# A change to a kernel

A Trainium2 kernel in raw Bass. Each change is traced through the code before it is run; then its result is given, and at the end why.

## The inputs

From the reference program:

~~~python
kernel_name = 'mk_xattn_ffn_d1_seqx_r4_f2c84f'
~~~

The reference program's inputs, by name, type and shape:

~~~text
x: float32 [1, 2048, 256]
ctx_768: float32 [1, 1601, 192]
L0_xattn_Wq: float32 [256, 1024]
L0_xattn_Wk: float32 [192, 1024]
L0_xattn_Wv: float32 [192, 1024]
L0_xattn_Wo: float32 [1024, 256]
L0_xattn_bo: float32 [256]
L0_ffn_router_w: float32 [8, 256]
L0_ffn_w1: float32 [8, 256, 1024]
L0_ffn_b1: float32 [8, 1024]
L0_ffn_w2: float32 [8, 1024, 256]
L0_ffn_b2: float32 [8, 256]
~~~

## The kernel

This version passes the check below. Parts that the changes do not touch are left out, as marked.

~~~python
from contextlib import ExitStack
import concourse.bass as bass
from concourse import mybir
ALU = mybir.AluOpType
ACT = mybir.ActivationFunctionType
AX = mybir.AxisListType
F32 = mybir.dt.float32
F32R = mybir.dt.float32r
BF16 = mybir.dt.bfloat16
I32 = mybir.dt.int32
U32 = mybir.dt.uint32
P = 128
EPS = 1e-5
def raw(ap):
    return ap.bitcast(F32)
class Shapes:
    def __init__(self, x, ctx, wq, router_w, w1):
        self.NT, self.D = x.shape[1], x.shape[2]
        self.NK, self.DC = ctx.shape[1], ctx.shape[2]
        self.DI = wq.shape[1]
        self.DH = 64
        self.H = self.DI // self.DH
        self.TT = self.NT // P
        self.KT = -(-self.NK // P)
        self.NKP = self.KT * P
        self.LAST = self.NK - (self.KT - 1) * P
        self.KD = self.D // P
        self.NP = self.H // 2
        self.QC = 512
# ... lines 30 to 35 stand in the diff
        self.MT += self.MT % 2
        self.QT = self.QC // P
        assert self.QT * self.MT <= self.MC and self.DC == P + P // 2
        self.E, self.HID = router_w.shape[0], w1.shape[2]
        self.HT = self.HID // P
        self.CAP = int(self.NT * 2.0 / self.E) + 1
def refine_rstd(dve, var, rstd, tmp, done, count):
    dve.tensor_tensor(tmp, rstd, rstd, ALU.mult).then_inc(done, 1)
    dve.wait_ge(done, count + 1)
    dve.scalar_tensor_tensor(out=tmp, in0=var, scalar=EPS, in1=tmp, op0=ALU.add, op1=ALU.mult).then_inc(done, 1)
    dve.wait_ge(done, count + 2)
    dve.tensor_scalar(tmp, tmp, -0.5, 1.5, ALU.mult, ALU.add).then_inc(done, 1)
    dve.wait_ge(done, count + 3)
    dve.tensor_tensor(rstd, rstd, tmp, ALU.mult).then_inc(done, 1)
    dve.wait_ge(done, count + 4)
def rows_of(hd):
    return slice(hd * (P // 2), (hd + 1) * (P // 2))
MJOBS = 13
ROUGH_LEAD = 2
def rough_scores(S, G, pe, bank, b, hd, c, j):
# ... lines 56 to 65 stand in the diff
    part = G.mx_part[:, hd * S.QT:(hd + 1) * S.QT, :]
    if j < MJOBS - 1:
        dve.tensor_reduce(part[:, j // S.MF, j % S.MF:j % S.MF + 1], bank[:, 0:S.MC], AX.X, ALU.max).then_inc(G.rough_used[hd], 1)
    else:
        dve.tensor_reduce(part[:, :, S.MF], bank[:, 0:S.QT * S.MT].rearrange("p (t k) -> p t k", k=S.MT), AX.X,
                          ALU.max).then_inc(G.rough_used[hd], 1)
def phase_prologue(nc, S, A, G, sem):
    with ExitStack() as ctx:
        def sb(name, shape, dt=F32):
            return ctx.enter_context(nc.sbuf_tensor(name, shape, dt))
        TT, KT, KD, LAST = S.TT, S.KT, S.KD, S.LAST
# ... lines 77 to 82 left out
        nt = sb("ln1_nt", [P, TT])
        eps = sb("ln1_eps", [P, 1])
# ... lines 85 to 91 stand in the diff
        v_slot = [c_in[:].rearrange("p t c -> p (t c)")[:, i * S.DI:(i + 1) * S.DI] for i in range(VS)]
        s_c, s_cz = sem("p_c_loaded"), sem("p_c_padded")
# ... lines 94 to 106 stand in the diff
        ct = [("c", range(4 * g, min(4 * g + 4, KT)), k) for g in range(-(-KT // 4)) for k in range(2)]
        tjobs = ct + xt
# ... lines 109 to 117 left out
        vjobs = [(kt, half) for kt in range(KT) for half in range(2)]
        LOADS = (48, 16, 48)
        NPJ = 4
        def width(n):
            return S.KC if n < NPJ else S.QC
        def proj_before(j):
            return {len(ct): (0, 1), len(ct) + 4: (2, 3)}.get(j, ())
        def rough_after(j):
            first = len(vjobs) - MJOBS - ROUGH_LEAD
# ... lines 127 to 134 stand in the diff
                sp.dma_start(c_in[:, 0:KT - 1, 0:S.DC],
                             A["ctx"][0, 0:(KT - 1) * P, :].rearrange("(t p) d -> p t d", p=P)).then_inc(s_c, 16)
# ... lines 137 to 147 left out
                for g in range(4):
                    t = slice(g * TT // 4, (g + 1) * TT // 4)
                    sp.dma_start(x_in[:, t, :], A["x"][0].rearrange("(t p) d -> p t d", p=P)[:, t, :]).then_inc(s_x[g], 16)
                sp.dma_start(w_in[1][:], A["wq"].rearrange("(k p) n -> p k n", p=P)).then_inc(s_w[1], 16)
                sp.wait_ge(s_wlo, 1)
                load_split(2, "wv")
                def store_weight(n, scr):
                    sp.wait_ge(s_whi, n + 1)
                    sp.wait_ge(s_wlo, n + 1)
# ... lines 157 to 163 stand in the diff
                    sp.dma_start(G.v_scr[:, kt, :], v_slot[kt % VS]).then_inc(s_vst[kt % VS], 16)
                store_weight(0, G.wk_scr)
                for kt in range(KT):
# ... lines 167 to 173 stand in the diff
            def _(pool):
                pool.memset(ident[:], 0.0).then_inc(s_id, 1)
# ... lines 176 to 185 left out
                pool.memset(raw(G.m_rows[:]), 0.0).then_inc(s_rows, 1)
                pool.memset(raw(G.ones_row[:]), 0.0).then_inc(s_rows, 1)
                pool.wait_ge(s_rows, 2)
                for hd in range(2):
                    pool.memset(raw(G.ones_row[hd * HP:hd * HP + 1, :]), 1.0).then_inc(s_rows, 1)
                    pool.wait_ge(s_rows, 3 + hd)
                for n in range(3):
# ... lines 193 to 198 stand in the diff
                dve.memset(eps[:], EPS).then_inc(s_eps, 1)
                def weight_hi(n):
                    dve.wait_ge(s_w[n], LOADS[n])
                    dve.tensor_copy(w_hi[n], w_in[n][:]).then_inc(s_whi, 1)
                def lo(j):
                    hi_t, lo_t, r0, n = targets(tjobs[j])
                    dve.wait_ge(s_ps, j + 1)
                    dve.wait_ge(s_hi, j + 1)
                    src = hi_t if r0 == 0 else G.c2[HP:P, tjobs[j][1][0] * P:(tjobs[j][1][-1] + 1) * P]
# ... lines 208 to 214 stand in the diff
                        weight_hi(0)
                for t in range(TT):
# ... lines 217 to 227 left out
                for t in range(TT):
                    dve.tensor_scalar(x_in[:, t, :], x_in[:, t, :], mv[:, t, 0:1], rstd[:, t:t + 1],
                                      ALU.subtract, ALU.mult).then_inc(s_xn, 1)
# ... lines 231 to 237 left out
                def rough(job):
                    for j in rough_after(job):
                        for hd in range(2):
                            dve.wait_ge(G.rough_ready[hd], j + 1)
                            rough_max(S, G, dve, ps[hd], hd, j)
                for kt in range(KT):
                    rough(2 * kt)
                    dve.wait_ge(s_v, 2 * kt + 2)
                    if kt >= VS:
                        dve.wait_ge(s_vst[kt % VS], 16 * (kt // VS))
                    dve.tensor_copy(v_slot[kt % VS][:, 512:1024], ps[4 + (2 * kt + 1) % 4][:]).then_inc(s_vev[1], 1)
                    rough(2 * kt + 1)
            @block.scalar
            def _(act):
                def hi(j):
                    hi_t, lo_t, r0, n = targets(tjobs[j])
                    act.wait_ge(s_ps, j + 1)
                    act.activation(hi_t, ps[j % 4][:, 0:n], ACT.Copy).then_inc(s_hi, 1)
                def proj_hi(n):
                    act.wait_ge(s_proj, n + 1)
                    act.activation(stage(n, 0), ps[4 + n % 4][:, 0:width(n)], ACT.Copy).then_inc(s_sthi, 1)
                for j in range(len(ct)):
                    hi(j)
# ... lines 261 to 263 left out
                for j in range(len(ct), NTJ):
                    for n in proj_before(j):
                        proj_hi(n)
                    hi(j)
# ... lines 268 to 273 stand in the diff
                    act.activation(v_slot[kt % VS][:, 0:512], ps[4 + (2 * kt) % 4][:], ACT.Copy).then_inc(s_vev[0], 1)
            @block.tensor
            def _(pe):
                def product(bank, terms):
                    for i, (a, b) in enumerate(terms):
                        last = pe.matmul(bank, a, b, start=(i == 0), stop=(i == len(terms) - 1))
                    return last
                def proj(n):
                    if n >= NPJ:
                        pe.wait_ge(s_stlo, n - NPJ + 1)
                    if n < NPJ:
                        hi, lo, cols = w_hi[0], w_lo[0], slice(n * S.KC, (n + 1) * S.KC)
                        terms = [(hi[:, 0, 0:P], G.c1_hi[:, cols]), (hi[:, 0, 0:P], G.c1_lo[:, cols]), (lo[:, 0, 0:P], G.c1_hi[:, cols]),
                                 (hi[:, 1, 0:P], G.c2[:, cols]), (lo[:, 1, 0:P], G.c2[:, cols])]
                    else:
                        hi, lo, cols = w_hi[1], w_lo[1], slice((n - NPJ) * S.QC, (n - NPJ + 1) * S.QC)
                        terms = [(w[:, k, 0:P], xt[:, k, cols]) for w, xt in ((hi, G.xt_hi), (hi, G.xt_lo), (lo, G.xt_hi))
                                 for k in range(KD)]
                    product(ps[4 + n % 4][:, 0:width(n)], terms).then_inc(s_proj, 1)
                pe.wait_ge(s_id, 2)
                pe.wait_ge(s_c, 64)
                for j, (src, tiles, k) in enumerate(tjobs):
                    if j == len(ct):
                        pe.wait_ge(s_lo, len(ct))
                        pe.wait_ge(s_whi, 1)
                        pe.wait_ge(s_wlo, 1)
# ... lines 300 to 310 left out
                pe.wait_ge(s_whi, 2)
                pe.wait_ge(s_wlo, 2)
                for n in range(NPJ, 2 * NPJ):
                    proj(n)
                pe.wait_ge(s_whi, 3)
                pe.wait_ge(s_wlo, 3)
                for j, (kt, half) in enumerate(vjobs):
                    if j < 4:
                        pe.wait_ge(s_stlo, NPJ + j + 1)
                    else:
                        pe.wait_ge(s_vev[half], kt - 1)
                    keys = slice(kt * P, (kt + 1) * P)
                    cols = slice(half * 512, half * 512 + 512)
# ... lines 324 to 326 left out
                    for r in rough_after(j):
                        for hd in range(2):
                            if r == 0:
                                pe.wait_ge(s_stlo, 2 * NPJ)
                            else:
                                pe.wait_ge(G.rough_used[hd], r)
                            rough_scores(S, G, pe, ps[hd], 0, hd, 0, r)
UNITS = 4
LAG = 2
RING = 4
DVE_TILES = (2, 3, 7, 12)
# ... lines 338 to 343 stand in the diff
PROJ_JOBS = len(PROJ_PLACES)
def wait_for(eng, s, count):
    if not (isinstance(count, int) and count <= 0):
        eng.wait_ge(s, count)
def tile_summed(t):
    tiles = DVE_TILES if t in DVE_TILES else POOL_TILES
    return t in DVE_TILES, max(tiles.index(t), 1)
def rough_job(u, s, last):
    ahead = 1 if s < MJOBS - MAHEAD else 2
    if last and u + ahead >= UNITS:
        return None
    return (s + MAHEAD) % MJOBS, ahead
def phase_attention(nc, S, A, G, sem):
    KT, DH, NP, UQ, QC, KC = S.KT, S.DH, S.NP, S.UQ, S.QC, S.KC
# ... lines 358 to 363 left out
    with ExitStack() as ctx:
        def sb(name, shape, dt=F32):
            return ctx.enter_context(nc.sbuf_tensor(name, shape, dt))
# ... lines 367 to 375 left out
        o_n = G.v_st[:, 0, :].rearrange("p (a q) -> p a q", a=2)
        o_sb, rec = G.v_st[:, 1, 0:QC], G.v_st[:, 1, QC:2 * QC]
# ... lines 378 to 388 stand in the diff
        ps_x = ctx.enter_context(nc.psum_tensor("ps_x", [P, QC], F32))
        w_loaded, v_loaded = sem("w_loaded"), [sem(f"v_loaded{b}") for b in range(2)]
        mrow_placed = sem("mrow_placed")
        o_stored = [sem(f"o_stored{b}") for b in range(2)]
        den_moved, rec_stored, rec_placed = sem("den_moved"), sem("rec_stored"), sem("rec_placed")
        scores_ready, exp_done, pv_done = sem("scores_ready"), sem("exp_done"), sem("pv_done")
# ... lines 395 to 400 stand in the diff
        den_ready, den_copied, rec_ready, o_copied, o_ready = sem("den_ready"), sem("den_copied"), sem("rec_ready"), sem("o_copied"), sem("o_ready")
        def x_wait(pe, p, u, s, last):
# ... lines 403 to 409 stand in the diff
        def pe_rough(pe, b, c, j, count):
            for hd in range(2):
                wait_for(pe, rough_used[hd], count)
                rough_scores(S, G, pe, ps_m[:, hd, :], b, hd, c, j)
        def dve_rough(dve, j, unit, count):
            if j == 0:
                wait_for(dve, max_ready, unit)
            for hd in range(2):
                dve.wait_ge(rough_ready[hd], count + 1)
                rough_max(S, G, dve, ps_m[:, hd, :], hd, j)
        def dve_max(dve, unit):
            for hd in range(2):
                dve.wait_ge(rough_used[hd], (unit + 1) * MJOBS)
            wait_for(dve, maxt_ready, unit)
            dve.tensor_reduce(mx[:], G.mx_part[:], AX.X, ALU.max).then_inc(max_ready, 1)
        def pe_maxt(pe, unit):
            pe.wait_ge(max_ready, unit + 1)
            pe.transpose(ps_x[0:NMU, 0:P], mx[:], G.ident[:]).then_inc(maxt_ready, 1)
        def act_mrow(act, unit):
            act.wait_ge(maxt_ready, unit + 1)
            wait_for(act, mrow_placed, 32 * unit)
            act.activation(m_row[:], ps_x[0:NMU, 0:P], ACT.Copy, scale=-1.0).then_inc(mrow_ready, 1)
        def sp_mrow(sp, unit, u):
            sp.wait_ge(mrow_ready, unit + 1)
# ... lines 434 to 444 stand in the diff
                terms = [(wq_s[:, 2 * part + k, :], xt[:, k, cols])
                         for part, xt in ((0, G.xt_hi), (0, G.xt_lo), (1, G.xt_hi)) for k in range(S.KD)]
            else:
                cols = slice(c * KC, (c + 1) * KC)
                terms = [(wk_s[:, 0, :], G.c1_hi[:, cols]), (wk_s[:, 0, :], G.c1_lo[:, cols]),
                         (wk_s[:, 2, :], G.c1_hi[:, cols]), (wk_s[:, 1, :], G.c2[:, cols]), (wk_s[:, 3, :], G.c2[:, cols])]
# ... lines 451 to 479 stand in the diff
                r = rows_of(hd)
                pe.matmul(ps_s[:, g % 2, hd * QC:(hd + 1) * QC], G.ones_row[r, :], G.m_rows[r, u % 2, :],
                          start=False, stop=True).then_inc(scores_ready, 1)
# ... lines 483 to 503 left out
        def act_o(act, unit):
            act.wait_ge(pv_done, (unit + 1) * KT)
            wait_for(act, o_ready, unit)
            act.activation(o_sb, ps_o[:], ACT.Copy).then_inc(o_copied, 1)
        def act_den(act, unit):
            act.wait_ge(den_ready, unit + 1)
            wait_for(act, den_moved, 32 * unit)
            act.activation(den_sb[:], ps_x[:], ACT.Copy).then_inc(den_copied, 1)
# ... lines 512 to 518 left out
        def sp_rec(sp, unit):
# ... lines 520 to 522 left out
            for b in range(2):
                sp.dma_start(rec[b * HP:(b + 1) * HP, :], G.rec_scr[b:b + 1, :].to_broadcast([HP, QC])).then_inc(rec_placed, 16)
# ... lines 525 to 529 left out
        def sp_store_o(sp, unit, pair, u):
            sp.wait_ge(o_ready, unit + 1)
            sp.dma_start(G.o_scr[pair, :, u * QC:(u + 1) * QC], o_n[:, u % 2, :]).then_inc(o_stored[u % 2], 16)
        def add_tile(eng, k, u, unit, slot, dve=False):
# ... lines 534 to 537 left out
            if k == 0:
# ... lines 539 to 542 left out
                other = probs[:, (u * KT + tiles[0]) % RING, :]
            else:
                eng.wait_ge(done, unit * (len(tiles) - 1) + k)
                other = acc
            eng.tensor_tensor(acc, other, probs[:, (u * KT + t) % RING, :], ALU.add).then_inc(done, 1)
        def pe_pair(pe, p, b, first=False, last=False):
            def rough(u, s):
                job = rough_job(u, s, last)
# ... lines 551 to 563 stand in the diff
                if u >= 0:
                    pe_pv(pe, g, p * SLOTS + g, unit, p, b)
                elif not first:
                    pe_pv(pe, g + SLOTS, p * SLOTS + g, unit, p - 1, 1 - b)
            def small(u, s):
                unit = p * UNITS + u
# ... lines 570 to 576 stand in the diff
                    x_wait(pe, p, u, s, last)
                    pe_maxt(pe, unit + 1)
            for u in range(UNITS):
                for n, group in enumerate(GROUPS):
# ... lines 581 to 588 left out
        def act_pair(act, p, b, first=False, last=False):
            def exponentials(u, s):
# ... lines 591 to 600 left out
                act.wait_ge(scores_ready, 2 * slot + 2)
                act.activation(probs[:, g % RING, :], ps_s[:, g % 2, :], ACT.Exp,
                               bias=G.pad_bias[:, 0:1] if s == KT - 1 else 0.0, scale=SCALE).then_inc(exp_done, 1)
            def copies(u, s):
                unit = p * UNITS + u
                if s == 0 and not (first and u == 0):
# ... lines 607 to 615 stand in the diff
                for group in GROUPS:
                    for s in group:
                        exponentials(u, s)
                    copies(u, group[-1])
                    if last and u == 1 and group[-1] == 6:
                        act.wait_ge(wo_loaded, 16)
                        act.activation(G.wo_hi[:], wo_in, ACT.Copy).then_inc(wo_hi_done, 1)
        def dve_pair(dve, p, b, first=False, last=False):
            for g in range(SLOTS):
                u, s = divmod(g, KT)
# ... lines 626 to 631 left out
                if job:
                    j, ahead = job
                    dve_rough(dve, j, unit + ahead, (unit + ahead) * MJOBS + j)
                if s == REC_SLOT and not (first and u == 0):
                    dve_rec(dve, unit - 1)
                if s == 0 and not (first and u == 0):
# ... lines 638 to 650 stand in the diff
                    pool_join(pool, (u - 1) % UNITS, unit - 1)
                for k in range(NPL):
# ... lines 653 to 658 stand in the diff
            if u == 2:
                for b in range(2):
# ... lines 661 to 673 stand in the diff
                    sp_ahead(sp, u)
                if not (first and u == 0):
# ... lines 676 to 679 left out
                if not (first and u == 0):
                    sp_store_o(sp, unit - 1, p if u else p - 1, (u - 1) % UNITS)
        G.last_den = lambda sp: sp_den(sp, NP * UNITS - 1)
        G.last_dve_rec = lambda dve: dve_rec(dve, NP * UNITS - 1)
        G.last_sp_rec = lambda sp: sp_rec(sp, NP * UNITS - 1)
        G.last_norm = lambda dve: norm(dve, NP * UNITS - 1, UNITS - 1)
        def last_store(sp):
            sp_store_o(sp, NP * UNITS - 1, NP - 1, UNITS - 1)
            sp.wait_ge(o_stored[1], 32 * NP)
        G.last_store = last_store
        def all_pairs(eng, pair):
            pair(eng, 0, 0, first=True)
            with eng.Fori(0, NP // 2 - 1) as i:
                pair(eng, 2 * i + 1, 1)
                pair(eng, 2 * i + 2, 0)
            pair(eng, NP - 1, 1, last=True)
        with nc.Block() as block:
            @block.sync
            def _(sp):
# ... lines 699 to 701 left out
                for b in range(2):
                    sp.wait_ge(o_stored[b], 32 * NP - 16 * b)
                sp.wait_ge(G.ot_ahead, 16)
            @block.tensor
            def _(pe):
# ... lines 707 to 712 left out
                pe.wait_ge(den_copied, NP * UNITS - 1)
                pe_den(pe, UNITS - 1, NP * UNITS - 1)
            @block.scalar
            def _(act):
                act_mrow(act, 0)
                all_pairs(act, act_pair)
                act_o(act, NP * UNITS - 1)
                act_den(act, NP * UNITS - 1)
            @block.vector
            def _(dve):
                dve_max(dve, 0)
                for j in range(MAHEAD):
                    dve_rough(dve, j, 1, MJOBS + j)
                all_pairs(dve, dve_pair)
# ... lines 727 to 735 stand in the diff
    BT = QC // P
    NB = TT // BT
    HN = 5 * NP // 8
    with ExitStack() as ctx:
        def sb(name, shape, dt=F32):
            return ctx.enter_context(nc.sbuf_tensor(name, shape, dt))
        wo_hi, wo_lo = G.wo_hi, G.wo_lo
        ot = [G.ot0, sb("ot1", [P, NP, QC])[:]]
# ... lines 744 to 774 left out
        with nc.Block() as block:
            @block.sync
            def _(sp):
                def load_ot(b, pairs):
                    sp.dma_start(ot[b % 2][:, pairs, :], G.o_scr[pairs, :, b * QC:(b + 1) * QC].rearrange("h p q -> p h q")).then_inc(ot_loaded[b % 2], 16)
# ... lines 780 to 805 left out
            def _(pool):
# ... lines 807 to 810 left out
                def lo(b):
# ... lines 812 to 814 left out
                    pool.tensor_tensor(ot_lo[b % 2][:, HN:NP, :], ot[b % 2][:, HN:NP, :], raw(ot_hi[b % 2][:, HN:NP, :]),
                                       ALU.subtract).then_inc(ot_lo_pool, 1)
# ... lines 817 to 823 left out
            def _(act):
                def hi(b):
# ... lines 826 to 829 left out
                    act.activation(ot_hi[b % 2][:, 0:HN, :], ot[b % 2][:, 0:HN, :], ACT.Copy).then_inc(ot_hi_done, 1)
                    if b == 0:
                        act.wait_ge(ot_loaded[b], 16)
                    act.activation(ot_hi[b % 2][:, HN:NP, :], ot[b % 2][:, HN:NP, :], ACT.Copy).then_inc(ot_hi_done, 1)
# ... lines 834 to 836 left out
                act.activation(rw_t[:].rearrange("p k e -> p (k e)"), ps_r[:, 0:S.KD * E], ACT.Copy).then_inc(small_copied, 1)
                act.activation(G.b1_t[:], ps_r[:, S.KD * E:S.KD * E + E * S.HT], ACT.Copy).then_inc(small_copied, 1)
# ... lines 839 to 852 left out
            def _(dve):
                def lo(b):
# ... lines 855 to 897 left out
            def _(pe):
# ... lines 899 to 918 left out
                for b in range(NB):
                    pe.wait_ge(ot_hi_done, 2 * b + 1)
                    pe.wait_ge(ot_lo_dve, b + 1)
                    for i in range(BT):
# ... lines 923 to 925 left out
                        cols = slice(i * P, (i + 1) * P)
# ... lines 927 to 945 left out
RT = 104
SEARCH_BITS = 30
def phase_experts(nc, S, A, G, sem, out):
    TT, D, E, HT, KD, CAP = S.TT, S.D, S.E, S.HT, S.KD, S.CAP
    ST = -(-CAP // RT)
    TAIL = CAP - (ST - 1) * RT
# ... lines 952 to 956 left out
    rows = [RT] * (ST - 1) + [TAIL]
    with ExitStack() as ctx:
        def sb(name, shape, dt=F32):
            return ctx.enter_context(nc.sbuf_tensor(name, shape, dt))
        def ps(name, shape):
            return ctx.enter_context(nc.psum_tensor(name, shape, F32))
# ... lines 963 to 966 left out
        part = sb("part", [P, 3], BF16)
# ... lines 968 to 970 left out
        before = sb("before", [P, P], BF16)
# ... lines 972 to 1022 left out
        def at(e):
# ... lines 1024 to 1079 left out
        def pe_xgt(pe, e, i, b, n):
# ... lines 1081 to 1087 left out
            bank, tiles = groups[n]
# ... lines 1089 to 1092 left out
        def act_xgt(act, e, n):
            act.wait_ge(xgt_ready, TJ * e + n + 1)
            src, hi, _ = xgt_views(n)
            act.activation(hi, src, ACT.Copy).then_inc(xgt_hi_done, 1)
        def dve_xgt(dve, e, n):
            dve.wait_ge(xgt_hi_done, TJ * e + n + 1)
            src, hi, lo = xgt_views(n)
            dve.tensor_tensor(lo, src, raw(hi), ALU.subtract).then_inc(xgt_lo_done, 1)
        def pe_h(pe, e, b, h):
# ... lines 1102 to 1105 left out
            cols = slice(h * P, (h + 1) * P)
# ... lines 1107 to 1124 left out
        def pe_y(pe, e, b, j):
# ... lines 1126 to 1129 left out
            bank = (ST * b + j) % 2
# ... lines 1131 to 1207 left out
        with nc.Block() as block:
            @block.sync
            def _(sp):
# ... lines 1211 to 1218 left out
            def _(pool):
# ... lines 1220 to 1253 left out
            def _(act):
# ... lines 1255 to 1260 left out
            def _(pe):
# ... lines 1262 to 1286 left out
            def _(dve):
# ... lines 1288 to 1292 left out
                with dve.Fori(0, ROUNDS // UNROLL) as group:
                    for k in range(UNROLL):
# ... lines 1295 to 1298 left out
                        for j in range(3):
                            with nc.allow_low_precision("counts of at most 128"):
                                dve.tensor_scalar(reached[:, j, :], scores_t[:], thr[:, j + 1:j + 2], None, ALU.is_ge, ALU.add,
                                                  accum_out=part[:, j:j + 1]).then_inc(parts_ready, 1)
# ... lines 1303 to 1359 left out
def build(nc, A, out, debug=None):
    S = Shapes(A["x"], A["ctx"], A["wq"], A["router_w"], A["w1"])
    G = Shared()
    with ExitStack() as top:
        def sem(name):
            return top.enter_context(nc.semaphore(name))
        G.wq_scr = nc.dram_tensor("wq_scr", [S.NP, P, 2, 2, P], F32).ap()
        G.wk_scr = nc.dram_tensor("wk_scr", [S.NP, P, 2, 2, P], F32).ap()
        G.v_scr = nc.dram_tensor("v_scr", [P, S.KT, S.DI], F32).ap()
        G.rec_scr = nc.dram_tensor("rec_scr", [2, S.QC], F32).ap()
        G.o_scr = nc.dram_tensor("o_scr", [S.NP, P, S.NT], F32).ap()
        G.table = nc.dram_tensor("table", [S.NT, S.D + S.E], F32).ap()
        G.ident = top.enter_context(nc.sbuf_tensor("ident", [P, P], F32))
        G.ones = top.enter_context(nc.sbuf_tensor("ones", [P, P], F32))
        G.pad_bias = top.enter_context(nc.sbuf_tensor("pad_bias", [P, 1], F32))
        G.scores = top.enter_context(nc.sbuf_tensor("scores", [P, S.E, S.TT], F32))
        G.b1_t = top.enter_context(nc.sbuf_tensor("b1_t", [P, S.E * S.HT], F32))
        with ExitStack() as first:
            def lasting(name, shape, dt=F32R):
                return first.enter_context(nc.sbuf_tensor(name, shape, dt))
            q0 = lasting("q0", [P, 2, S.NT])
# ... lines 1381 to 1387 stand in the diff
                def sb(name, shape, dt=F32R):
                    return att.enter_context(nc.sbuf_tensor(name, shape, dt))
# ... lines 1390 to 1398 stand in the diff
                G.rough_used = [sem(f"rough_used{hd}") for hd in range(2)]
                phase_prologue(nc, S, A, G, sem)
# ... lines 1401 to 1423 left out
~~~

## The check

Each version is built for the chip and then run in the instruction-level simulator with its race detector on. The run must end, and the outputs must be finite and agree with the reference within bounds. A version can fail by a data race, a semaphore race, a deadlock, NaN or inf, wrong values, a read of memory that it has not written, or a refusal by the build. The simulator fills memory that was never written with NaN and refuses most reads of bytes that still belong to an earlier tile.

## Change 1, to the kernel above

~~~diff
--- before.py
+++ after.py
@@ -30,6 +30,7 @@
         self.QB = self.NT // self.QC
         self.UQ = 2 * self.QC
         self.KC = self.NKP // 4
+        self.DIFF = self.NKP - 2 * P
         self.MC = 512
         self.MF = self.NK // self.MC
         self.MT = self.NK - self.MF * self.MC
@@ -56,10 +57,10 @@
     rows, q0 = rows_of(hd), c * S.QC
     if j < MJOBS - 1:
         t, k0 = q0 + (j // S.MF) * P, (j % S.MF) * S.MC
-        last = pe.matmul(bank[:, 0:S.MC], G.q_hi[b][rows, t:t + P], G.k_hi[b][rows, k0:k0 + S.MC], start=True, stop=True)
+        last = pe.matmul(bank[:, 0:S.MC], G.q_hi[rows, t:t + P], G.k_hi[b][rows, k0:k0 + S.MC], start=True, stop=True)
     else:
         for i in range(S.QT):
-            last = pe.matmul(bank[:, i * S.MT:(i + 1) * S.MT], G.q_hi[b][rows, q0 + i * P:q0 + (i + 1) * P],
+            last = pe.matmul(bank[:, i * S.MT:(i + 1) * S.MT], G.q_hi[rows, q0 + i * P:q0 + (i + 1) * P],
                              G.k_hi[b][rows, S.NK - S.MT:S.NK], start=True, stop=True)
     last.then_inc(G.rough_ready[hd], 1)
 def rough_max(S, G, dve, bank, hd, j):
@@ -85,7 +86,7 @@
         c_in = sb("c_in", [P, KT, 2 * P])
         w_in = [sb(f"w_in{n}", [P, 2, S.DI]) for n in range(2)]
         w_in.append(w_in[0])
-        w_hi = [sb(f"w_hi{n}", [P, 2, S.DI], F32R)[:] for n in range(2)] + [G.wo_hi[:].rearrange("p (k a) n -> p k (a n)", k=2)]
+        w_hi = [G.wk_hi, sb("w_hi1", [P, 2, S.DI], F32R)[:]] + [G.wo_hi[:].rearrange("p (k a) n -> p k (a n)", k=2)]
         w_lo = [sb(f"w_lo{n}", [P, 2, S.DI], F32R)[:] for n in range(2)] + [G.wo_lo[:].rearrange("p (k a) n -> p k (a n)", k=2)]
         ps = [ctx.enter_context(nc.psum_tensor(f"pro_ps{i}", [P, 512], F32)) for i in range(8)]
         VS = KT * 2 * P // S.DI
@@ -94,13 +95,15 @@
         s_x = [sem(f"p_x_loaded{i}") for i in range(4)]
         s_w = [sem(f"p_w_loaded{i}") for i in range(3)]
         s_eps, s_stats, s_mv, s_std, s_rstd, s_xn = (sem(f"p_{n}") for n in ("eps", "stats", "mv", "std", "rstd", "xn"))
-        s_whi, s_wlo, s_wst = sem("p_whi"), sem("p_wlo"), sem("p_wstored")
+        s_whi, s_wlo, s_wst = sem("p_whi"), sem("p_wlo"), [sem(f"p_wstored{n}") for n in range(2)]
         s_ps, s_hi, s_lo = sem("p_ps_ready"), sem("p_hi_done"), sem("p_lo_done")
         s_v = sem("p_v_ready")
         s_vev = [sem(f"p_v_copied{i}") for i in range(2)]
         s_vst = [sem(f"p_v_stored{i}") for i in range(VS)]
         s_id, s_ones = sem("p_ident"), sem("p_ones")
         s_rows = sem("p_rows")
+        kf = G.v_st[:].rearrange("p a n -> p (a n)")[:, 0:S.NKP]
+        s_first_lo, s_diff, s_diff_hi, s_diff_lo = (sem(f"p_{n}") for n in ("first_lo", "diff", "diff_hi", "diff_lo"))
         s_proj, s_sthi, s_stlo = sem("p_proj_ready"), sem("p_stage_hi"), sem("p_stage_lo")
         ident = G.ident
         xt = [("x", range(4 * g, 4 * g + 4), k) for g in range(TT // 4) for k in range(KD)]
@@ -127,8 +130,8 @@
             return [j - first] if first <= j < first + MJOBS else []
         def stage(n, part):
             if n < NPJ:
-                return (G.k_hi, G.k_lo)[part][0][:, n * S.KC:(n + 1) * S.KC]
-            return (G.q_hi, G.q_lo)[part][0][:, (n - NPJ) * S.QC:(n - NPJ + 1) * S.QC]
+                return (G.k_hi[0], kf)[part][:, n * S.KC:(n + 1) * S.KC]
+            return (G.q_hi, G.q_lo)[part][:, (n - NPJ) * S.QC:(n - NPJ + 1) * S.QC]
         with nc.Block() as block:
             @block.sync
             def _(sp):
@@ -157,7 +160,7 @@
                     for k in range(2):
                         for part, w in ((0, w_hi[n]), (1, w_lo[n])):
                             sp.dma_start(scr[:, :, part, k, :].rearrange("h p c -> p h c"),
-                                         raw(w[:, k, :]).rearrange("p (h c) -> p h c", c=P)).then_inc(s_wst, 16)
+                                         raw(w[:, k, :]).rearrange("p (h c) -> p h c", c=P)).then_inc(s_wst[n], 16)
                 def store_v(kt):
                     sp.wait_ge(s_vev[0], kt + 1)
                     sp.wait_ge(s_vev[1], kt + 1)
@@ -167,7 +170,8 @@
                     store_v(kt)
                     if kt == KT // 2:
                         store_weight(1, G.wq_scr)
-                sp.wait_ge(s_wst, 128)
+                for n in range(2):
+                    sp.wait_ge(s_wst[n], 64)
                 for i in range(VS):
                     sp.wait_ge(s_vst[i], 16 * len(range(i, KT, VS)))
             @block.gpsimd
@@ -193,6 +197,13 @@
                     pool.wait_ge(s_w[n], LOADS[n])
                     pool.wait_ge(s_whi, n + 1)
                     pool.tensor_tensor(w_lo[n], w_in[n][:], raw(w_hi[n]), ALU.subtract).then_inc(s_wlo, 1)
+                d = S.DIFF
+                pool.wait_ge(s_stlo, NPJ)
+                pool.tensor_tensor(kf[:, 0:d], kf[:, S.NKP - d:S.NKP], kf[:, 0:d], ALU.subtract).then_inc(s_diff, 1)
+                pool.wait_ge(s_diff, 1)
+                pool.wait_ge(s_diff_hi, 1)
+                pool.wait_ge(s_wst[0], 64)
+                pool.tensor_tensor(G.d_lo[0][:, 0:d], kf[:, 0:d], raw(G.d_hi[0][:, 0:d]), ALU.subtract).then_inc(s_diff_lo, 1)
             @block.vector
             def _(dve):
                 dve.memset(c_in[HP:P, KT - 1, :], 0.0).then_inc(s_cz, 1)
@@ -208,7 +219,14 @@
                     dve.tensor_tensor(lo_t, ps[j % 4][r0:P, 0:n], raw(src), ALU.subtract).then_inc(s_lo, 1)
                 def proj_lo(n):
                     dve.wait_ge(s_sthi, n + 1)
-                    dve.tensor_tensor(stage(n, 1), ps[4 + n % 4][:, 0:width(n)], raw(stage(n, 0)), ALU.subtract).then_inc(s_stlo, 1)
+                    if n == 0:
+                        dve.tensor_tensor(G.d_hi[0][:, S.DIFF:S.NKP], ps[4][:, 0:2 * P], raw(G.k_hi[0][:, 0:2 * P]),
+                                          ALU.subtract).then_inc(s_first_lo, 1)
+                        dve.wait_ge(s_first_lo, 1)
+                    if n < NPJ:
+                        dve.tensor_copy(stage(n, 1), ps[4 + n % 4][:, 0:width(n)]).then_inc(s_stlo, 1)
+                    else:
+                        dve.tensor_tensor(stage(n, 1), ps[4 + n % 4][:, 0:width(n)], raw(stage(n, 0)), ALU.subtract).then_inc(s_stlo, 1)
                 for j in range(len(ct)):
                     lo(j)
                     if j == 2:
@@ -268,6 +286,9 @@
                 for n in range(NPJ, 2 * NPJ):
                     proj_hi(n)
                 for kt in range(KT):
+                    if kt == 1:
+                        act.wait_ge(s_diff, 1)
+                        act.activation(G.d_hi[0][:, 0:S.DIFF], kf[:, 0:S.DIFF], ACT.Copy).then_inc(s_diff_hi, 1)
                     act.wait_ge(s_v, 2 * kt + 1)
                     if kt >= VS:
                         act.wait_ge(s_vst[kt % VS], 16 * (kt // VS))
@@ -338,6 +359,11 @@
 POOL_TILES = (0, 1, 4, 5, 6, 8, 9, 10, 11)
 GROUPS = ((0,), (1, 2), (3, 4), (5, 6), (7, 8), (9, 10), (11, 12))
 PROJ_PLACES = tuple((u, s) for u in range(UNITS) for s in (2, 8))
+PROJ_BLOCKS = (("q", 3), ("k", 0), ("q", 0), ("k", 1), ("k", 2), ("k", 3), ("q", 1), ("q", 2))
+DIFF_POOL = ((1, 0), (1, 5), (2, 0), (2, 5))
+DIFF_HI = ((1, 4), (1, 10), (2, 4), (2, 12))
+DIFF_LO = ((1, 6), (1, 12), (2, 6), (3, 3))
+DIFF_KEEP = ((1, 8), (2, 0), (2, 8))
 DEN_SLOT, MROW_SLOT = 4, 10
 MAX_SLOT, REC_SLOT, NORM_ADD = 9, 7, 6
 MAHEAD = 4
@@ -378,11 +404,11 @@
         v0 = sb("v0", [P, NP * S.D])
         v = [v0[:, 0:KT * P].rearrange("p (t d) -> p t d", d=P), sb("v1", [P, KT, P])[:]]
         wo_in = v0[:].rearrange("p (h d) -> p h d", d=S.D)
-        G.k_hi.append(sb("k_hi1", [P, S.NKP], F32R)[:])
-        G.k_lo.append(sb("k_lo1", [P, S.NKP], F32R)[:])
-        G.q_hi.append(sb("q_hi1", [P, S.NT], F32R)[:])
-        G.q_lo.append(sb("q_lo1", [P, S.NT], F32R)[:])
-        k_hi, k_lo, q_hi, q_lo = G.k_hi, G.k_lo, G.q_hi, G.q_lo
+        k1 = sb("k1", [P, 3, S.NKP], F32R)
+        kw = sb("kw", [P, 2 * P + KC])
+        for n, x in enumerate((G.k_hi, G.d_hi, G.d_lo)):
+            x.append(k1[:, n, :])
+        k_hi, d_hi, d_lo, q_hi, q_lo = G.k_hi, G.d_hi, G.d_lo, G.q_hi, G.q_lo
         ps_s = ctx.enter_context(nc.psum_tensor("ps_s", [P, 2, 2 * QC], F32))
         ps_m = ctx.enter_context(nc.psum_tensor("ps_m", [P, 2, QC], F32))
         ps_o = ctx.enter_context(nc.psum_tensor("ps_o", [P, QC], F32))
@@ -395,6 +421,8 @@
         rough_ready, rough_used = G.rough_ready, G.rough_used
         max_ready, maxt_ready, mrow_ready = (sem(n) for n in ("max_ready", "maxt_ready", "mrow_ready"))
         proj_ready, stage_hi, stage_lo = sem("proj_ready"), sem("stage_hi"), sem("stage_lo")
+        first_lo, diff_done, diff_hi_done, diff_lo_done = (sem(n) for n in ("first_lo", "diff_done", "diff_hi_done", "diff_lo_done"))
+        tail_kept = sem("tail_kept")
         summed_dve, summed_pool = sem("summed_dve"), sem("summed_pool")
         joined = sem("joined")
         wo_loaded, wo_hi_done, wo_split = sem("wo_loaded"), sem("wo_hi_done"), sem("wo_split")
@@ -403,7 +431,7 @@
             first = isinstance(p, int) and p == 0
             users = [((a, DEN_SLOT), den_copied, UNITS * p + a) for a in range(1 if first else 0, UNITS)]
             users += [((a, MROW_SLOT), mrow_ready, UNITS * p + a + 2) for a in range(UNITS)]
-            users += [(at, stage_lo, PROJ_JOBS * p + n + 1) for n, at in enumerate(PROJ_PLACES) if not last]
+            users += [(at, stage_lo, proj_count(p, n) + 1) for n, at in enumerate(PROJ_PLACES) if proj_here(n, first, last)]
             users = [((-1, MROW_SLOT), mrow_ready, UNITS * p + 1)] + [x for x in users if x[0] < (u, s)]
             at, copied, count = max(users, key=lambda x: x[0])
             pe.wait_ge(copied, count)
@@ -434,11 +462,16 @@
             for hd in range(2):
                 sp.dma_start(raw(G.m_rows[hd * HP:hd * HP + 1, u % 2, :]),
                              raw(m_row[hd * S.QT:(hd + 1) * S.QT, :])).then_inc(mrow_placed, 16)
+        def proj_here(n, first, last):
+            return not first if n == 0 else not last
+        def proj_count(p, n):
+            return PROJ_JOBS * p + n - 1
         def block_of(n):
-            return n >= UNITS, n % UNITS
+            kind, c = PROJ_BLOCKS[n]
+            return kind == "q", c
         def pe_proj(pe, n, pair):
             is_q, c = block_of(n)
-            if n == 0:
+            if n == 1:
                 pe.wait_ge(w_loaded, 32 * pair)
             if is_q:
                 cols = slice(c * QC, (c + 1) * QC)
@@ -451,29 +484,66 @@
             for i, (w, m) in enumerate(terms):
                 last = pe.matmul(ps_x[:, 0:QC if is_q else KC], w, m, start=(i == 0), stop=(i == len(terms) - 1))
             last.then_inc(proj_ready, 1)
-        def stage(n, b):
+        def act_proj(act, n, b, count):
             is_q, c = block_of(n)
-            w = QC if is_q else KC
-            return w, [x[b][:, c * w:(c + 1) * w] for x in ((q_hi, q_lo) if is_q else (k_hi, k_lo))]
-        def act_proj(act, n, b, count):
-            w, (hi, lo) = stage(n, b)
             act.wait_ge(proj_ready, count + 1)
-            act.activation(hi, ps_x[:, 0:w], ACT.Copy).then_inc(stage_hi, 1)
-        def dve_proj(dve, n, b, count):
-            w, (hi, lo) = stage(n, b)
+            if is_q:
+                act.activation(q_hi[:, c * QC:(c + 1) * QC], ps_x[:], ACT.Copy).then_inc(stage_hi, 1)
+            else:
+                act.activation(k_hi[b][:, c * KC:(c + 1) * KC], ps_x[:, 0:KC], ACT.Copy).then_inc(stage_hi, 1)
+        def dve_proj(dve, n, b, count, p):
+            is_q, c = block_of(n)
             dve.wait_ge(stage_hi, count + 1)
-            dve.tensor_tensor(lo, ps_x[:, 0:w], raw(hi), ALU.subtract).then_inc(stage_lo, 1)
+            if is_q:
+                cols = slice(c * QC, (c + 1) * QC)
+                dve.tensor_tensor(q_lo[:, cols], ps_x[:], raw(q_hi[:, cols]), ALU.subtract).then_inc(stage_lo, 1)
+                return
+            if c == 0:
+                dve.tensor_tensor(d_hi[b][:, S.DIFF:S.NKP], ps_x[:, 0:2 * P], raw(k_hi[b][:, 0:2 * P]), ALU.subtract).then_inc(first_lo, 1)
+                dve.wait_ge(first_lo, p + 1)
+            else:
+                dve.wait_ge(tail_kept, (UNITS - 1) * p + c)
+            dve.tensor_copy(kw[:, 2 * P:2 * P + KC], ps_x[:, 0:KC]).then_inc(stage_lo, 1)
+        def diff_cols(c):
+            first = 0 if c else 2 * P
+            return slice(first, KC), slice(c * KC + first - 2 * P, (c + 1) * KC - 2 * P)
+        def pool_diff(pool, c, p):
+            cols, _ = diff_cols(c)
+            pool.wait_ge(stage_lo, proj_count(p, PROJ_BLOCKS.index(("k", c))) + 1)
+            pool.tensor_tensor(kw[:, cols], kw[:, cols.start + 2 * P:cols.stop + 2 * P], kw[:, cols], ALU.subtract).then_inc(diff_done, 1)
+        def act_diff(act, c, b, p):
+            cols, to = diff_cols(c)
+            act.wait_ge(diff_done, UNITS * p + c + 1)
+            act.activation(d_hi[b][:, to], kw[:, cols], ACT.Copy).then_inc(diff_hi_done, 1)
+        def dve_diff(dve, c, b, p):
+            cols, to = diff_cols(c)
+            dve.wait_ge(diff_hi_done, UNITS * p + c + 1)
+            dve.tensor_tensor(d_lo[b][:, to], kw[:, cols], raw(d_hi[b][:, to]), ALU.subtract).then_inc(diff_lo_done, 1)
+        def act_keep(act, c, p):
+            act.wait_ge(diff_lo_done, UNITS * p + c + 1)
+            act.activation(kw[:, 0:2 * P], kw[:, KC:KC + 2 * P], ACT.Copy).then_inc(tail_kept, 1)
         def sp_load_w(sp, pair):
             sp.dma_start(raw(wq_s[:]), G.wq_scr[pair].rearrange("p a k c -> p (a k) c")).then_inc(w_loaded, 16)
             sp.dma_start(raw(wk_s[:]), G.wk_scr[pair].rearrange("p a k c -> p (a k) c")).then_inc(w_loaded, 16)
         def sp_load_v(sp, pair, b):
             sp.dma_start(v[b], G.v_scr.rearrange("p t (h d) -> h p t d", d=P)[pair]).then_inc(v_loaded[b], 16)
         def pe_scores(pe, g, u, s, b, unit):
-            keys, qs = slice(s * P, (s + 1) * P), slice(u * QC, (u + 1) * QC)
-            for n, (k, q) in enumerate(((k_hi, q_hi), (k_lo, q_hi), (k_hi, q_lo))):
+            qs = slice(u * QC, (u + 1) * QC)
+            if s < 2:
+                keys = slice(s * P, (s + 1) * P)
+                hi, lo = k_hi[b][:, keys], d_hi[b][:, S.DIFF + s * P:S.DIFF + (s + 1) * P]
+            else:
+                keys = slice((s - 2) * P, (s - 1) * P)
+                hi, lo = d_hi[b][:, keys], d_lo[b][:, keys]
+            for n, (k, q) in enumerate(((hi, q_hi), (lo, q_hi), (hi, q_lo))):
                 for hd in range(2):
                     r = rows_of(hd)
-                    pe.matmul(ps_s[:, g % 2, hd * QC:(hd + 1) * QC], k[b][r, keys], q[b][r, qs], start=(n == 0), stop=False)
+                    last = pe.matmul(ps_s[:, g % 2, hd * QC:(hd + 1) * QC], k[r, :], q[r, qs], start=(s < 2 and n == 0), stop=(s >= 2 and n == 2),
+                                     skip_group_check=(s >= 2))
+                    if s >= 2 and n == 2:
+                        last.then_inc(scores_ready, 1)
+            if s >= 2:
+                return
             if s == 0:
                 pe.wait_ge(mrow_placed, 32 * (unit + 1))
             for hd in range(2):
@@ -551,13 +621,22 @@
                 if job:
                     j, ahead = job
                     other = u + ahead >= UNITS
+                    c = (u + ahead) % UNITS
+                    n = {("q", 0): PROJ_BLOCKS.index(("k", 2))}.get(("q", c), PROJ_BLOCKS.index(("q", c)))
+                    made = p if other or n == 0 else p - 1
                     if j == 0 and not (first and not other):
-                        pe.wait_ge(stage_lo, PROJ_JOBS * (p if other else p - 1) + UNITS + 1 + (u + ahead) % UNITS)
+                        pe.wait_ge(stage_lo, proj_count(made, n) + 1)
+                    if j == S.MF - 1 and c == 0 and other:
+                        pe.wait_ge(stage_lo, proj_count(made, PROJ_BLOCKS.index(("k", 3))) + 1)
                     pe_rough(pe, 1 - b if other else b, (u + ahead) % UNITS, j, (p * UNITS + u + ahead) * MJOBS + j)
             def scores(u, s):
                 g = u * KT + s
                 if not (first and g < 2):
                     pe.wait_ge(exp_done, p * SLOTS + g - 1)
+                if g == 0 and not first:
+                    pe.wait_ge(first_lo, p)
+                if g == 2 and not first:
+                    pe.wait_ge(diff_lo_done, UNITS * p)
                 pe_scores(pe, g, u, s, b, p * UNITS + u)
             def values(u, s):
                 unit, g = p * UNITS + u, u * KT + s
@@ -570,7 +649,7 @@
                 if s == DEN_SLOT and not (first and u == 0):
                     x_wait(pe, p, u, s, last)
                     pe_den(pe, (u - 1) % UNITS, unit - 1)
-                if (u, s) in PROJ_PLACES and not last:
+                if (u, s) in PROJ_PLACES and proj_here(PROJ_PLACES.index((u, s)), first, last):
                     x_wait(pe, p, u, s, last)
                     pe_proj(pe, PROJ_PLACES.index((u, s)), p + 1)
                 if s == MROW_SLOT and not (last and u == UNITS - 1):
@@ -607,9 +686,13 @@
                     act_o(act, unit - 1)
                 if s == DEN_SLOT and not (first and u == 0):
                     act_den(act, unit - 1)
-                if (u, s) in PROJ_PLACES and not last:
+                if (u, s) in DIFF_KEEP and not last:
+                    act_keep(act, DIFF_KEEP.index((u, s)), p)
+                if (u, s) in PROJ_PLACES and proj_here(PROJ_PLACES.index((u, s)), first, last):
                     n = PROJ_PLACES.index((u, s))
-                    act_proj(act, n, 1 - b, PROJ_JOBS * p + n)
+                    act_proj(act, n, 1 - b, proj_count(p, n))
+                if (u, s) in DIFF_HI and not last:
+                    act_diff(act, DIFF_HI.index((u, s)), 1 - b, p)
                 if s == MROW_SLOT and not (last and u == UNITS - 1):
                     act_mrow(act, unit + 1)
             for u in range(UNITS):
@@ -638,13 +721,15 @@
                     add_tile(dve, ND - 1, (u - 1) % UNITS, unit - 1, slot - KT, dve=True)
                 if s - 1 in DVE_TILES[2:]:
                     add_tile(dve, DVE_TILES.index(s - 1) - 1, u, unit, slot - s, dve=True)
-                if divmod(g - 1, KT) in PROJ_PLACES and not last:
+                if divmod(g - 1, KT) in PROJ_PLACES and proj_here(PROJ_PLACES.index(divmod(g - 1, KT)), first, last):
                     n = PROJ_PLACES.index(divmod(g - 1, KT))
-                    dve_proj(dve, n, 1 - b, PROJ_JOBS * p + n)
+                    dve_proj(dve, n, 1 - b, proj_count(p, n), p)
+                if (u, s) in DIFF_LO and not last:
+                    dve_diff(dve, DIFF_LO.index((u, s)), 1 - b, p)
                 if last and u == 1 and s == 7:
                     dve.wait_ge(wo_hi_done, 1)
                     dve.tensor_tensor(G.wo_lo[:], wo_in, raw(G.wo_hi[:]), ALU.subtract).then_inc(wo_split, 1)
-        def pool_pair(pool, p, first=False):
+        def pool_pair(pool, p, b, first=False, last=False):
             for u in range(UNITS):
                 unit = p * UNITS + u
                 if not (first and u == 0):
@@ -653,6 +738,8 @@
                     add_tile(pool, k, u, unit, p * SLOTS + u * KT)
                     if k == NORM_ADD and not (first and u == 0):
                         norm(pool, unit - 1, (u - 1) % UNITS)
+                    if (u, k) in DIFF_POOL and not last:
+                        pool_diff(pool, DIFF_POOL.index((u, k)), p)
         def sp_ahead(sp, u):
             if u == 0:
                 sp.dma_start(wo_in, A["wo"].rearrange("(h p) n -> p h n", p=P)).then_inc(wo_loaded, 16)
@@ -661,13 +748,12 @@
                     sp.wait_ge(o_stored[b], 32 * (NP - 1) + 16 * (1 - b))
                 sp.dma_start(G.ot0[:, 0:NP - 1, :], G.o_scr[0:NP - 1, :, 0:QC].rearrange("h p q -> p h q")).then_inc(G.ot_ahead, 16)
         def sp_pair(sp, p, b, first=False, last=False):
-            if not last:
-                wait_for(sp, proj_ready, PROJ_JOBS * p)
-                sp_load_w(sp, p + 1)
             if not first:
                 sp.wait_ge(pv_done, p * SLOTS)
             if not last:
                 sp_load_v(sp, p + 1, 1 - b)
+                wait_for(sp, proj_ready, PROJ_JOBS * p)
+                sp_load_w(sp, p + 1)
             for u in range(UNITS):
                 unit = p * UNITS + u
                 if last:
@@ -727,9 +813,7 @@
                 add_tile(dve, ND - 1, UNITS - 1, NP * UNITS - 1, NP * SLOTS - KT, dve=True)
             @block.gpsimd
             def _(pool):
-                pool_pair(pool, 0, first=True)
-                with pool.Fori(1, NP) as p:
-                    pool_pair(pool, p)
+                all_pairs(pool, pool_pair)
                 pool_join(pool, UNITS - 1, NP * UNITS - 1)
 def phase_output(nc, S, A, G, sem, out):
     TT, D, E, NP, QC = S.TT, S.D, S.E, S.NP, S.QC
@@ -1381,7 +1465,9 @@
             G.v_st = lasting("v_st", [P, 2, S.DI], F32)
             G.den_sb = lasting("den_sb", [P, S.QC], F32)
             G.den_c, G.rec_c = (lasting(n, [16, 2 * S.QC // 16], F32) for n in ("den_c", "rec_c"))
-            G.ot0 = raw(q0[:]).rearrange("p a n -> p (a n)").rearrange("p (h q) -> p h q", q=S.QC)
+            k0 = lasting("k0", [P, 2 * S.NKP + 2 * S.DI])
+            G.wk_hi = k0[:, 2 * S.NKP:2 * S.NKP + 2 * S.DI].rearrange("p (k n) -> p k n", k=2)
+            G.ot0 = raw(k0[:, 0:S.NP * S.QC]).rearrange("p (h q) -> p h q", q=S.QC)
             G.wo_hi, G.wo_lo = lasting("wo_hi", [P, S.NP, S.D]), lasting("wo_lo", [P, S.NP, S.D])
             G.ot_ahead = sem("ot_ahead")
             with ExitStack() as att:
@@ -1390,9 +1476,8 @@
                 G.xt_hi, G.xt_lo = sb("xt_hi", [P, S.KD, S.NT]), sb("xt_lo", [P, S.KD, S.NT])
                 G.c1_hi, G.c1_lo, G.c2 = sb("c1_hi", [P, S.NKP]), sb("c1_lo", [P, S.NKP]), sb("c2", [P, S.NKP])
                 G.x_in = sb("x_in", [P, S.TT, S.D], F32)
-                k0 = sb("k0", [P, 2, S.NKP])
-                G.k_hi, G.k_lo = [k0[:, 0, :]], [k0[:, 1, :]]
-                G.q_hi, G.q_lo = [q0[:, 0, :]], [q0[:, 1, :]]
+                G.k_hi, G.d_hi, G.d_lo = ([k0[:, n * S.NKP:(n + 1) * S.NKP]] for n in range(3))
+                G.q_hi, G.q_lo = q0[:, 0, :], q0[:, 1, :]
                 G.m_rows, G.ones_row = sb("m_rows", [P, 2, S.QC]), sb("ones_row", [P, P])
                 G.mx_part = sb("mx_part", [P, S.UQ // P, 4], F32)
                 G.rough_ready = [sem(f"rough_ready{hd}") for hd in range(2)]
~~~

### Trace

1. Inventory of the diff.
- `DIFF = NKP - 2P`.
- Rough scores read one `q_hi`.
- Prologue: `w_hi[0]` becomes `G.wk_hi` inside `k0`. `s_wst` is split in two. `kf` lies over `v_st`. There are new semaphores and new Pool, Activation and Vector work on `d_hi[0]`, `d_lo[0]`.
- Attention tables: `PROJ_BLOCKS`, `DIFF_POOL/HI/LO/KEEP`.
- Attention buffers: `k1`, `kw`, and a single q.
- `x_wait`, `pe_proj`, `act_proj` and `dve_proj` are recounted. `pool_diff`, `act_diff`, `dve_diff`, `act_keep` are added.
- `pe_scores` accumulates in PSUM for s >= 2. New PE waits come with it.
- The SP weight load moves after the V load. The Pool loop uses `all_pairs`.
- `ot0` moves from `q0` to `k0`, which becomes lasting.

2. Shapes. UNITS=4 and QC=512 give NT=2048. GROUPS gives KT=13, so NKP=1664, KC=416, DIFF=1408. MJOBS=13 means MF=3. NP=8, DI=1024, D=256. `k0` has 3328+2048=5376 columns: k_hi 0:1664, d_hi 1664:3328, d_lo 3328:4992, wk_hi 3328:5376. `ot0` covers 0:4096.

3. Does `wk_hi` collide with `d_lo[0]`? Pool writes `d_lo[0][:,0:1408]` after `s_wst[0]` reaches 64, which is four DMAs of 16 on that semaphore alone. PE reads of `w_hi[0]` end with proj(3), covered by `s_stlo >= 4`. Pool's own read for `w_lo[0]` precedes PE through `s_wlo`. `d_hi` ends at 3328, where wk_hi starts. No collision.

4. Prologue values. `proj_lo(0)` puts k minus k_hi for keys 0..255 in `d_hi[0][:,1408:1664]`, then copies the bank to `kf`. Both wait for `s_sthi`, so Activation has left the bank. Pool forms kf[i] = kf[i+256] - kf[i] in place. An ascending pass reads i+256 before any write reaches it, and the two-port Vector hazard in the Trainium skill concerns single-source copies on that engine. Activation at kt==1 waits for `s_diff`. Pool reaches it after `w_lo[2]`, which PE already required before any vjob, so nothing waits in a circle.

5. The same overlap in `kw`, by hand. For c=0, columns 256:416 receive kw[512:672]-kw[256:416], which is k[256+m]-k[m] for m=0..159; the target is 0:160. Keep copies kw[416:672] = k[160:416] to kw[0:256], which is disjoint. For c=1, column j gives k[416+j]-k[160+j]; the target is 160:576. For c=3 the target is 992:1408. The coverage is exact and kw's end 672 equals 2P+KC.

6. Scores in PSUM. Is bank g%2 at s the one used at s-2 of the same unit? g=13u+s, so yes. s=0 and s=1 each start a group in their own parity with the -m term added; s>=2 adds q·(k_s-k_{s-2}), so the -m term stays. PE touches the bank only after `exp_done` covers g-2. The written bits stay set, since each `start` hits a whole bank only at s<2, and the two heads sit in different banks. `scores_ready` rises twice per slot, as `2 * slot + 2` expects. The telescoping takes at most six fp32 steps, a small error.

7. Projection counts. Pair 0 skips n=0; n=1..7 have counts 0..6. Pair 1 n=0 has count 7, n=1 has 8. Pair 7 has only n=0, count 55. These agree with 8p+n-1. Pool waits for k0 at 8p+1, k1 at 8p+3, k2 at 8p+4, k3 at 8p+5: all match the order.

8. Can the single q be overwritten while live? q3 is made at (0,2) of its own pair, after the previous unit 3 scores. q0 is made at (1,2), after unit 0. q1 is made at (3,2) and q2 at (3,8), both after their units. PE matmuls complete in program order, so `proj_ready` covers the earlier reads. First rough reads: q0 at (2,9), q1 at (3,9), q2 at (0,9), q3 at (1,9). The waits are k2's count (which includes q0), 8p+6, 8(p-1)+7 and 8p. Exact scores of each block come later on PE, so they inherit them. Rough j=0 reads keys 0..511, j=1 up to 1023, both inside k0..k2 (1248). j=2 at (2,11) waits for k3.

9. Weights. q3 of pair p needs pair p's `wq_s`. SP reloads only after `proj_ready >= 8p`, which that very projection reaches. Could SP, stopped there, be needed before (0,2)? The row maxima of unit 4p were placed in the previous iteration, V was loaded a pair ahead, and the denominator first moves after slot 4. The V load precedes the wait. No cycle.

10. Handoffs around `kw`, middle pair.
- k0: DVE (0,9), Pool (1,0), Activation (1,4), DVE (1,6), keep (1,8).
- k1: DVE (1,9) waits `tail_kept` 3p+1. Pool k=5 adds tile 9 first. Activation (1,10), DVE (1,12), keep (2,0).
- k2: DVE (2,3), Pool (2,0), Activation (2,4), DVE (2,6), keep (2,8).
- k3: DVE (2,9), Pool (2,5), Activation (2,12), DVE (3,3).

Pool stopped at (2,0) until DVE (2,3) has already summed tile 1, so exp(2,4), which reuses tile 0's ring slot, is free. Pool at k=5 has tile 8 summed, so exp(·,12) runs. DVE (2,3) needs only `stage_hi` from Activation (2,2) and PE rough work. All Activation places are last members of groups (0, 4, 8, 10, 12), so none is skipped. Next pair's k0 overwrites kw after DVE itself waited for `diff_hi_done` 4p+4; that covers Pool and Activation.

11. `d_hi`, `d_lo`, `k_hi` of buffer 1-b: first written after the PE projection at (0,8), later than the previous pair's scores. On reading, g==0 waits `first_lo >= p` and g==2 waits `diff_lo_done >= 4p`. One and four increments per pair match.

12. `ps_x` users: `x_wait` lists n=0 except in the first pair and n>=1 except in the last; (0,2) falls back to `mrow_ready` 4p+1, (0,4) to stage_lo 8p. DVE reads the bank after Activation, and `stage_lo` follows both DVE reads.

13. `ot0` is loaded in pair 7, unit 2. Buffer 0 was last read in pair 6, and `pv_done` plus `o_stored` waits order that. Nothing in pair 7 writes it.

14. Space. Prologue is even (+8 KiB, -8 KiB). Attention changes by 2048+4992+672-7424=288 floats, 1152 bytes. The full attention total cannot be formed because lines 367 to 375 are left out. The output phase gains 21 KiB, with the attention buffers apparently released.

15. Legality. Pool touches only SBUF. Float32r outputs are written by engines as float32r. `skip_group_check` covers reopened groups. Activation copies are plain.

16. Weighing. No fault was found. The riskiest access is the accumulation onto PSUM left from s-2, closed by `pe.wait_ge(exp_done, p * SLOTS + g - 1)` and the parity of g. Remaining doubt lies in the unseen space total and the overlapping in-place subtraction. The forecast is that the version passes.

Verdict before the run: it passes the check (chance of passing: 82 in 100).

### Result

The version passed the check.

## Why change 1 passed

A near version failed with a data race:

~~~text
RaceCondition: Single-core race (core 0)
WRITE(q0) without proper synchronization with prior op READ(q0) which is PE instruction #4856, but this WRITE is only synchronized with PE instructions through #4845. The current op is SDMA packets on HWDGE queue of SP (qSPDynamicHW) engines 0,1,2,3,4,5,6,7,8,9,10,11,12,13,14,15 (#295 on engine 0).
Prior Instruction I-4710 :  PE Matmult out=[dt.float32@ps_s_set+1024:[[2048, 128], [1, 512]]] in=[dt.float32r@q0_set+512:[[4096, 64], [1, 512]], dt.float32r@k1_set+4608:[[4992, 64], [1, 128]]] start_tensor_calc=False stop_tensor_calc=False tile_size=(64, 128) tile_position=(0, 0) 
[cut]
~~~

From that version to this one:

~~~diff
--- before.py
+++ after.py
@@ -87,5 +87,5 @@
         w_in = [sb(f"w_in{n}", [P, 2, S.DI]) for n in range(2)]
         w_in.append(w_in[0])
-        w_hi = [G.d_lo0[:].rearrange("p (k n) -> p k n", k=2), sb("w_hi1", [P, 2, S.DI], F32R)[:]] + [G.wo_hi[:].rearrange("p (k a) n -> p k (a n)", k=2)]
+        w_hi = [G.wk_hi, sb("w_hi1", [P, 2, S.DI], F32R)[:]] + [G.wo_hi[:].rearrange("p (k a) n -> p k (a n)", k=2)]
         w_lo = [sb(f"w_lo{n}", [P, 2, S.DI], F32R)[:] for n in range(2)] + [G.wo_lo[:].rearrange("p (k a) n -> p k (a n)", k=2)]
         ps = [ctx.enter_context(nc.psum_tensor(f"pro_ps{i}", [P, 512], F32)) for i in range(8)]
@@ -1466,5 +1466,7 @@
             G.den_sb = lasting("den_sb", [P, S.QC], F32)
             G.den_c, G.rec_c = (lasting(n, [16, 2 * S.QC // 16], F32) for n in ("den_c", "rec_c"))
-            G.ot0 = raw(q0[:]).rearrange("p a n -> p (a n)").rearrange("p (h q) -> p h q", q=S.QC)
+            k0 = lasting("k0", [P, 2 * S.NKP + 2 * S.DI])
+            G.wk_hi = k0[:, 2 * S.NKP:2 * S.NKP + 2 * S.DI].rearrange("p (k n) -> p k n", k=2)
+            G.ot0 = raw(k0[:, 0:S.NP * S.QC]).rearrange("p (h q) -> p h q", q=S.QC)
             G.wo_hi, G.wo_lo = lasting("wo_hi", [P, S.NP, S.D]), lasting("wo_lo", [P, S.NP, S.D])
             G.ot_ahead = sem("ot_ahead")
@@ -1475,7 +1477,5 @@
                 G.c1_hi, G.c1_lo, G.c2 = sb("c1_hi", [P, S.NKP]), sb("c1_lo", [P, S.NKP]), sb("c2", [P, S.NKP])
                 G.x_in = sb("x_in", [P, S.TT, S.D], F32)
-                k0 = sb("k0", [P, 2, S.NKP])
-                G.d_lo0 = sb("d_lo0", [P, 2 * S.DI])
-                G.k_hi, G.d_hi, G.d_lo = [k0[:, 0, :]], [k0[:, 1, :]], [G.d_lo0[:, 0:S.NKP]]
+                G.k_hi, G.d_hi, G.d_lo = ([k0[:, n * S.NKP:(n + 1) * S.NKP]] for n in range(3))
                 G.q_hi, G.q_lo = q0[:, 0, :], q0[:, 1, :]
                 G.m_rows, G.ones_row = sb("m_rows", [P, 2, S.QC]), sb("ones_row", [P, P])
~~~

The place most easily broken is the early load `sp.dma_start(G.ot0[:, 0:NP - 1, :], ...)`, issued in the last pair at `u == 2`. After the change one `q_hi` and one `q_lo` in `q0` serve every pair, so PE reads `q0` to the end of pair 7.

This version places `G.ot0 = raw(k0[:, 0:S.NP * S.QC])`, columns 0 to 4095 of buffer 0. Pair 7 runs as `pair(eng, NP - 1, 1, last=True)` and reads `k1`. Buffer 0 was last read in pair 6, and SP passes `sp.wait_ge(pv_done, p * SLOTS)` before the load. The `not last` guards stop new writes to it.

The near version kept `G.ot0 = raw(q0[:])...`. Its message names an SDMA write of `q0` from SP's queue against PE reading `q0_set+512` and `k1_set+4608`. Offset 4608 lies 1280 into `d_lo[1]` (start 3328), so the matmul is unit 1, slot 12 of a pair on buffer 1, likely pair 7. SP was synchronized with PE only through #4845, short of #4856. The rule, that a write must be ordered after an earlier read of the same bytes, comes from the message.

`k0` became lasting so that `ot0` outlives attention; wk_hi's overlap with `d_lo[0]` is closed by `pool.wait_ge(s_wst[0], 64)` and `pool.wait_ge(s_stlo, NPJ)`.

The trace in hindsight. The forecast was right. Step 13 decided it: "Buffer 0 was last read in pair 6" holds, with `pv_done` at 7 × 52 = 364. It did not say why `q0` would no longer serve, though step 8 traced its lifetime. One statement in step 10 is too narrow: "DVE (2,3) needs only `stage_hi` from Activation (2,2) and PE rough work" leaves out `dve.wait_ge(tail_kept, (UNITS - 1) * p + c)`, which `dve_proj` also passes for k2. The conclusion stands, because Activation issues that keep at (2,0), before (2,2), and the keep waits only for Vector work of (1,12). The recounts agree: counts 0 to 6, 7, 8 and 55; targets 0:160, 160:576 and 992:1408; 288 floats, 1152 bytes; 21 KiB. The pass settles the space doubt of step 14, which rested on left-out lines, and, in the simulator, the overlapping subtraction of steps 4 and 5. Step 10's tile numbers rest partly on left-out lines of `add_tile`. Chip behaviour: not run.

To carry over. When a double buffer becomes a single one, look for every later-phase tensor laid over it and prefetched early, and check that the storage it overlays is idle in the last iteration and that the load waits for its last reader.
